# A change to a kernel

A Trainium2 kernel in raw Bass. Each change is traced through the code before it is run; then its result is given, and at the end why.

## The inputs

The reference program's inputs, by name, type and shape:

~~~text
x: float32 [64, 32, 512]
itok_B_0_15: int32 [64]
itok_B_6_15: int32 [64]
itok_Bx16_0_63: int32 [64, 16]
itok_B_207_1644: int32 [64]
L0_cond_weights: float32 [16, 32, 32]
L1_cond_base_weight: float32 [512, 512]
L1_cond_base_bias: float32 [512]
L1_cond_lora_A_w: float32 [32, 16, 512]
L1_cond_lora_B_w: float32 [32, 512, 16]
L2_cond_Wq: float32 [4096, 512]
L2_cond_Wk: float32 [1024, 512]
L2_cond_Wv: float32 [1024, 512]
L2_cond_Wo: float32 [512, 4096]
L2_cond_q_norm_w: float32 [128]
L2_cond_k_norm_w: float32 [128]
L2_cond_k_cache: float32 [64, 32, 8, 128]
L2_cond_v_cache: float32 [64, 32, 8, 128]
L3_cond_weights: float32 [16, 32, 32]
~~~

## The kernel

This version passes the check below. Parts that the changes do not touch are left out, as marked.

~~~python
from contextlib import ExitStack
import concourse.bass as bass
import numpy as np
from concourse import mybir
F32 = mybir.dt.float32
F32R = mybir.dt.float32r
I32 = mybir.dt.int32
ALU = mybir.AluOpType
ACT = mybir.ActivationFunctionType
B, C, T = 64, 32, 512
D, HQ, HK = 128, 32, 8
REP = HQ // HK
PAGES, PSIZE, NPP = 64, 32, 16
L = NPP * PSIZE
RANK, LORAS = 16, 32
CONDS = 16
P = 128
BT = P // C
# ... lines 19 to 24 stand in the diff
NU = B * HK
SPLIT_AT = 5
SPLIT_LAG = 4
FIRST_AT = {8: 0, 13: 1}
LAG = 3
# ... lines 30 to 36 stand in the diff
NEG = -1e30
TWO_PI = 2.0 * np.pi
C1 = 6.28125
C2 = float(np.float32(1.93500518798828125e-3))
C3 = float(np.float32(TWO_PI - 6.28125 - 1.93500518798828125e-3))
ROUND = 1.5 * 2.0 ** 23
PI_IN = float(np.nextafter(np.float32(np.pi), np.float32(0)))
def ge(eng, sem, val):
    if not isinstance(val, int) or val > 0:
        eng.wait_ge(sem, val)
def build(nc, x, cond_row, id_row, bt_row, idx_pages, seq_tok, seq_all, w0, w3, wb, bias,
          lora_a, lora_b, wqk, wv, wo, qn, kn, kT_cache, v_cache, ident_c, iota_c, row_c, invf_c,
          hmask_c, out):
    ctx = ExitStack()
    with ctx:
        def sb(name, shape, dt=F32):
            return ctx.enter_context(nc.sbuf_tensor(name, shape, dt))
# ... lines 54 to 57 left out
        qkT_d = nc.dram_tensor("qkT_d", (B, D, QKB, P), F32, kind="Internal").ap()
# ... lines 59 to 62 left out
        regA = sb("regA", [P, HQ * T])
        x2T_hi, x2T_lo = (rounded(f"x2T_{part}", atA, i * HC * NT * P, HC * NT * P)[:, :].rearrange("p (c n) -> p c n", c=HC)
                          for i, part in enumerate(("hi", "lo")))
        WSZ = H2 * T
        wo_hi, wo_lo = (rounded(f"wo_{part}", atA, i * WSZ, WSZ)[:, :] for i, part in enumerate(("hi", "lo")))
        wo_raw = regA[:, WSZ:2 * WSZ]
        KSZ, VSZ, OSZ = (NPP + 1) * HK * PSIZE, 4 * HK * D, VB * D
        KV = KSZ + VSZ + OSZ
        atK = -(-nc.sbuf_base // 32) * 32
        regK = sb("regK", [P, 2 * KV])
        k_sb = [regK[:, i * KV:i * KV + KSZ].rearrange("p (s h t) -> p s h t", s=NPP + 1, h=HK) for i in range(2)]
# ... lines 74 to 78 left out
        o3_parts = [rounded(f"o3_{part}", atK, KV + (2 + i) * H2 * P, H2 * P)[:, :] for i, part in enumerate(("hi", "lo"))]
        tabs = regK[:, KV:KV + 4 * NT * D].rearrange("p (k t d) -> p k t d", k=4, t=NT)
        at = [0]
        def inK(n):
            at[0] += n
            assert at[0] <= 2 * KV
            return regK[:, at[0] - n:at[0]]
        x2_sb = [inK(T) for _ in range(4)]
        wb_lo = rounded("wb_lo", atK, at[0], HC * T)[:, :]
        wb_sb = inK(HC * T)
        x_sb = [inK(T) for _ in range(4)]
        x1_sb = [inK(T) for _ in range(4)]
        x1T_sb = [inK(T) for _ in range(4)]
        bd0 = [inK(P) for _ in range(4)]
        a4 = [inK(BT * HC * RANK).rearrange("p (c n) -> p c n", c=HC) for _ in range(4)]
        b4 = [inK(T) for _ in range(4)]
# ... lines 95 to 101 stand in the diff
        def inC(n):
            at[0] += n
            assert at[0] <= CSZ
            return regC[:, at[0] - n:at[0]]
        def parts(name, n):
            at[0] += n
            assert at[0] <= CSZ
            return rounded(name, atC, at[0] - n, n)[:, :]
        w_hi = [parts(f"w_hi{i}", HC * T) for i in range(2)]
        w_raw = [regC[:, at[0] + i * HC * T:at[0] + (i + 1) * HC * T] for i in range(2)]
        w_lo = [parts(f"w_lo{i}", HC * T) for i in range(2)]
        t12 = [inC(T) for _ in range(4)]
        t1_sb = [t12[i].rearrange("p (h d) -> p h d", h=4) for i in range(2)]
        t2_sb = [t12[2 + i].rearrange("p (h d) -> p h d", h=4) for i in range(2)]
        trig = [regC[:, 4 * HC * T + i * NT * (D // 2):4 * HC * T + (i + 1) * NT * (D // 2)] for i in range(2)]
        wb_hi = rounded("wb_hi", atC, 4 * HC * T, HC * T)[:, :]
        qr_sb = [inC(T) for _ in range(4)]
        x1T_hi, x1T_lo = ([rounded(f"x1T_{part}{i}", atC, at[0] - 2 * T + (2 * k + i) * T, T)[:, :] for i in range(2)]
                          for k, part in enumerate(("hi", "lo")))
        st_sb = [inC(T) for _ in range(2)]
        sq_sb = inC(T)
        qn_sb = qr_sb[0].rearrange("p (k d) -> p k d", k=4)[:, 0:2, :]
        hmask = qr_sb[0][0:BT * RANK, 2 * P:3 * P]
        invf, seqi = qr_sb[0][:, 3 * P:3 * P + D // 2], qr_sb[0][:, 3 * P + D // 2:4 * P].bitcast(I32)
        idxi = qr_sb[1][:, 0:B * 4].bitcast(I32)
# ... lines 127 to 148 stand in the diff
        rowc = sb("rowc", [P, 1])
        seqt = sb("seqt", [P, NT], I32)
        pos = sb("pos", [P, NT])
        seqf = sb("seqf", [P, B])
        HD = D // 2
        ang, turns, red = (regK[:, KV + (i + 4) * NT * HD:KV + (i + 5) * NT * HD] for i in range(3))
# ... lines 155 to 161 stand in the diff
        ss = sb("ss", [P, 4, 4])
        sd = sb("sd", [P, 4, 4])
        rstd = sb("rstd", [P, 4, 4])
        epsc = sb("epsc", [P, 1])
        nmx = sb("nmx", [P, 4])
        rs = sb("rs", [P, 4])
        rinv = sb("rinv", [P, 4])
        warm = sb("warm", [P, 2])
        hold = sb("hold", [P, 4])
        S = [ctx.enter_context(nc.psum_tensor(f"S{i}", [P, 1024], F32)) for i in range(2)]
        bank4 = [ctx.enter_context(nc.psum_tensor(f"bank{i}", [P, 512], F32)) for i in range(4, 8)]
        bank = [S[0][:, 0:512], S[0][:, 512:1024], S[1][:, 0:512], S[1][:, 512:1024]] + [b[:, :] for b in bank4]
        pT, oP, yP = bank[4:6], bank[6], bank[7]
        S0 = 512 - 9 * PSIZE
        scores = [S[i][:, S0:S0 + KW] for i in range(2)]
# ... lines 177 to 183 left out
        s_ones, s_zero, s_zero3 = sem("s_ones"), sem("s_zero"), sem("s_zero3")
# ... lines 185 to 194 left out
        s_khi, s_klo = sem("s_khi"), sem("s_klo")
# ... lines 196 to 198 left out
        s_rot, s_qr, s_tq, s_qT = sem("s_rot"), sem("s_qr"), sem("s_tq"), sem("s_qT")
# ... lines 200 to 202 left out
        s_k = [sem(f"s_k{i}") for i in range(2)]
        s_v = [sem(f"s_v{i}") for i in range(2)]
        s_vs = [sem(f"s_vs{i}") for i in range(2)]
        s_qhi, s_qp = sem("s_qhi"), sem("s_qp")
        s_mask, s_qk, s_mx, s_exp, s_ri, s_p = (sem(f"s_{x}") for x in ("mask", "qk", "mx", "exp", "ri", "p"))
        s_ta, s_tb, s_evA, s_evB = sem("s_ta"), sem("s_tb"), sem("s_evA"), sem("s_evB")
        s_pv, s_po = sem("s_pv"), sem("s_po")
        s_ohi, s_oev, s_ost, s_ostst = sem("s_ohi"), sem("s_oev"), sem("s_ost"), sem("s_ostst")
        s_wo, s_x2r, s_x2y, s_x2yst = sem("s_wo"), sem("s_x2r"), sem("s_x2y"), sem("s_x2yst")
        s_o3 = [sem(f"s_o3{i}") for i in range(2)]
        s_xy = [sem(f"s_xy{i}") for i in range(2)]
        s_o3hi, s_o3lo, s_wo3, s_x3 = sem("s_o3hi"), sem("s_o3lo"), sem("s_wo3"), sem("s_x3")
        s_bd3 = [sem(f"s_bd3{i}") for i in range(2)]
        s_l3, s_out, s_outst = sem("s_l3"), sem("s_out"), sem("s_outst")
        LATE = 16 * 10
        KLOAD = 16 * (NPP + 2)
# ... lines 219 to 231 stand in the diff
                i, j, t = tile(i, j)
                sp.dma_start(x_sb[j], x[bass.ds(t, 1)].rearrange("a p n -> p (a n)")).then_inc(s_xin[j], 16)
            def load_b(i, j):
                i, j, t = tile(i, j)
                _, rows = nc.values_load_multi_w_load_instructions(
                    ids[0:1, bass.ds(t * BT, BT)], engines=SP, min_val=0, max_val=LORAS - 1)
                for b in range(BT):
                    sp.dma_start(b4[j][b * RANK:(b + 1) * RANK, :],
                                 lora_b[bass.ds(rows[b], 1)].rearrange("a r n -> r (a n)")).then_inc(s_bin[j], 16)
            for j in range(2):
                load_x(0, j)
            sp.dma_start(wb_sb, wb.rearrange("p c n -> p (c n)")).then_inc(s_wb, 16)
# ... lines 244 to 266 left out
            for dst, src in ((seqt[:], seq_tok), (invf, invf_c), (rowc[:], row_c), (qn_sb[:, 0, :], qn), (qn_sb[:, 1, :], kn),
                             (btab[:], bt_row), (iota[:], iota_c), (seqi, seq_all), (idxi, idx_pages), (w3_sb[:], w3)):
                sp.dma_start(dst, src).then_inc(s_late, 16)
            sp.wait_ge(s_late, LATE)
            for j in range(VB):
                for t in range(NT):
                    sp.wait_ge(s_vc, j * NT + t + 1)
                    sp.dma_start(v_d[:, t * P:(t + 1) * P, j, :].rearrange("r p d -> p r d"),
                                 st_sb[t % 2].rearrange("p (r d) -> p r d", r=REP)).then_inc(s_vst[t % 2], 16)
                sp.wait_ge(s_vp, (j + 1) * NT)
                sp.wait_ge(s_w, 16 * (2 + j))
                sp.dma_start(w_raw[j], wqk[j].rearrange("p c n -> p (c n)")).then_inc(s_w, 16)
            def load_pages(b, par, first=0, count=NPP):
                _, pages = nc.values_load_multi_w_load_instructions(
                    btab[0:1, bass.ds(b * NPP + first, count)], engines=SP, min_val=0, max_val=PAGES - 1)
# ... lines 282 to 290 stand in the diff
                for r in range(REP):
                    sp.dma_start(vo_sb[par][r * C:(r + 1) * C, :],
                                 v_d[r, bass.ds(b * C, C), :, :].rearrange("p j d -> p (j d)")).then_inc(s_vs[par], 16)
            sp.wait_ge(s_x2T, NT)
            for j in range(4):
                sp.wait_ge(s_x2st[j], 16 * (NT // 4))
            load_pages(0, 0)
            def store_qk(e, t):
                sp.wait_ge(s_qT, e * NT + t + 1)
                sp.dma_start(qkT_d[t * BT:(t + 1) * BT, :, bass.ds(e, 1), :].rearrange("b p a n -> p b (a n)"),
                             st_sb[t % 2].rearrange("p (b n) -> p b n", b=BT)).then_inc(s_qst[t % 2], 16)
            with sp.Fori(0, (QKB - 2) // 2) as ee:
                for k in range(2):
                    e = ee * 2 + k
                    for t in range(NT):
                        store_qk(e, t)
                        if t == NT - LAG:
                            sp.dma_start(w_raw[k],
                                         wqk[bass.ds(e + 2, 1)].rearrange("a p c n -> p (a c n)")).then_inc(s_w, 16)
            for t in range(NT):
                store_qk(QKB - 2, t)
            for t in range(NT):
                store_qk(QKB - 1, t)
                if t == 2:
# ... lines 315 to 325 stand in the diff
            sp.dma_start(wo_raw, wo[0]).then_inc(s_wo_in, 16)
            def group(g, first, last):
# ... lines 328 to 336 stand in the diff
                    sp.wait_ge(s_ost, g * BT + (k + 1))
# ... lines 338 to 344 stand in the diff
                        sp.wait_ge(s_x2y, g)
                        sp.dma_start(x2_d[bass.ds(g - 1, 1)].rearrange("a p n -> p (a n)"), x2r).then_inc(s_x2yst, 16)
                    if k == 1:
                        ge(sp, s_x2yst, g * 16)
                        sp.dma_start(x2r, x2_d[bass.ds(g, 1)].rearrange("a p n -> p (a n)")).then_inc(s_x2r, 16)
            group(0, True, False)
            with sp.Fori(1, NT - 1) as g:
# ... lines 352 to 358 stand in the diff
                sp.dma_start(o3_raw[i], oT_d[bass.ds(g, 1)].rearrange("a p b n -> p (a b n)")).then_inc(s_o3[i], 16)
            def load_xy(g, i):
                sp.dma_start(xy[i], x2_d[bass.ds(g, 1)].rearrange("a p n -> p (a n)")).then_inc(s_xy[i], 16)
            def store_out(g, i):
                sp.wait_ge(s_out, g + 1)
                sp.dma_start(out[bass.ds(g, 1)].rearrange("a p n -> p (a n)"), xy[i]).then_inc(s_outst, 16)
            for i in range(2):
                load_o(i, i)
            sp.wait_ge(s_x2y, NT)
            sp.dma_start(x2_d[NT - 1], x2r).then_inc(s_x2yst, 16)
            sp.wait_ge(s_x2yst, 16 * NT)
            for i in range(2):
                load_xy(i, i)
            sp.wait_ge(s_ostst, 16 * B)
# ... lines 373 to 390 left out
        def _(pool):
# ... lines 392 to 394 left out
            def pick(i, j):
                ge(pool, s_hmm, i * 4 - 3 + j)
                _, rows = nc.values_load_multi_w_load_instructions(
                    ids[0:1, bass.ds(i * 16 + 4 * j, BT)], engines=PL, min_val=0, max_val=LORAS - 1)
# ... lines 399 to 402 left out
            for j in range(4):
                pick(0, j)
            with pool.Fori(1, NT // 4) as i:
                for j in range(4):
                    pick(i, j)
            pool.wait_ge(s_x2T, NT)
            for j in range(4):
                pool.wait_ge(s_x2st[j], 16 * (NT // 4))
            def next_idx(b, k):
                nc.gpsimd.tensor_copy(idx[k][:], idx_all[:, bass.ds(b * 4, 4)]).then_inc(s_idx, 1)
            def gather_v(k, par, m):
# ... lines 414 to 421 stand in the diff
            next_idx(2, 2)
            pool.wait_ge(s_idx, 2)
            for m in range(4):
                gather_v(0, 0, m)
            def add_halves(e, t):
                pool.wait_ge(s_rot, e * NT + t + 1)
                ge(pool, s_tq, e * NT + t - 3)
                qv = qr_sb[t % 4].rearrange("p (h d) -> p h d", h=4)
                for lo, hi in ((0, HD), (HD, 0)):
                    nc.gpsimd.tensor_tensor(qv[:, :, lo:lo + HD], t1_sb[t % 2][:, :, lo:lo + HD],
                                            t2_sb[t % 2][:, :, hi:hi + HD], ALU.add).then_inc(s_qr, 1)
            for t in range(NT):
                add_halves(0, t)
# ... lines 435 to 456 stand in the diff
                        b = g * BT + (k + 2)
                        pool.wait_ge(s_idx, b + 1)
                        pool.wait_ge(s_po, g * (2 * BT) + 2 * (k + 1))
                        next_idx(b + 1, (k + 3) % 4)
# ... lines 461 to 471 stand in the diff
                step(0, u)
                if 2 <= u < 6:
                    gather_v(1, 1, u - 2)
            with pool.Fori(0, NT - 1) as g:
                for u in range(ROT, UG):
                    step(g, u)
                for u in range(ROT):
                    step(g + 1, u)
            for u in range(ROT, UG):
                step(NT - 1, u)
            pool.wait_ge(s_po, NU // 4)
# ... lines 483 to 485 left out
        def _(act):
            def pick(dst, table, tile, done):
                _, cs = nc.values_load_multi_w_load_instructions(
                    cond[0:1, bass.ds(tile * BT, BT)], engines=[mybir.EngineType.Activation], min_val=0, max_val=CONDS - 1)
                for b in range(BT):
                    at = slice(b * C, (b + 1) * C)
                    nc.scalar.copy(dst[at, at], table[at, bass.ds(cs[b], 1), :].rearrange("p a d -> p (a d)")).then_inc(done, 1)
            def x1_turned(i, j):
                i, j, t = tile(i, j)
                act.wait_ge(s_tx1, t + 1)
                nc.scalar.copy(x1T_sb[j], bank[4]).then_inc(s_x1T, 1)
                act.wait_ge(s_x1T, t + 1)
                nc.scalar.copy(x1T_hi[j % 2], x1T_sb[j]).then_inc(s_x1hi, 1)
# ... lines 499 to 501 left out
            def x2_turned(i, j):
                i, j, t = tile(i, j)
                act.wait_ge(s_tx2, t + 1)
                nc.scalar.copy(x2T_hi[:, :, bass.ds(t * P, P)],
                               bank[6 + j % 2].rearrange("p (c n) -> p c n", c=HC)).then_inc(s_x2T, 1)
                act.dma_start(x2_d[bass.ds(t, 1)].rearrange("a p n -> p (a n)"), x2_sb[j]).then_inc(s_x2st[j], 16)
            def split_w(block, k, c):
                if c == 0:
                    act.wait_ge(s_w, 16 * block + 16)
                at = slice(c * T, (c + 1) * T)
                nc.scalar.copy(w_hi[k][:, at], w_raw[k][:, at]).then_inc(s_whi, 1)
# ... lines 513 to 523 left out
            for dst, src in ((ident[:], ident_c), (hmask, hmask_c)):
                act.dma_start(dst, src).then_inc(s_const, 16)
            act.wait_ge(s_warm, 1)
            nc.scalar.copy(warm[:, 1:2], warm[:, 0:1])
# ... lines 528 to 534 left out
            for c in range(HC):
                nc.scalar.copy(wb_hi[:, c * T:(c + 1) * T], wb_sb[:, c * T:(c + 1) * T]).then_inc(s_wbhi, 1)
# ... lines 537 to 541 left out
            for j in range(VB):
                for t in range(NT):
                    u = j * NT + t
                    act.wait_ge(s_vp, u + 1)
                    ge(act, s_vst[t % 2], 16 * (u // 2))
                    nc.scalar.copy(st_sb[t % 2], bank[t % 4]).then_inc(s_vc, 1)
# ... lines 548 to 561 left out
            def evac(e, t):
                act.wait_ge(s_tq, e * NT + t + 1)
                ge(act, s_qst[t % 2], e * 128 + 16 * (t // 2))
                nc.scalar.copy(st_sb[t % 2].rearrange("p (b h s) -> p h b s", b=BT, h=4),
# ... lines 566 to 574 left out
                for t in range(NT):
                    squares(*ahead(e, t))
                    evac(e, t)
                    if 0 <= t - SPLIT_AT < HC:
                        split_w(e + (VB + 1), 1 - k, t - SPLIT_AT)
            block_qk(0, 0)
            with act.Fori(0, QKB // 2 - 1) as ee:
                block_qk(ee * 2 + 1, 1)
                block_qk(ee * 2 + 2, 0)
            def split_k(n, u, pair):
                b, h = u // HK % 2, u % HK
                if h == 0:
# ... lines 587 to 592 stand in the diff
                nc.scalar.activation(p, p, ACT.Exp, bias=nmx[:, u % 4:u % 4 + 1],
                                     scale=-1.0, accum_out=rs[:, u % 4:u % 4 + 1]).then_inc(s_exp, 1)
            def out_heads(g, u):
                q = (u - 4) // 4
                act.wait_ge(s_po, g * HK + (q + 1))
                if q % 2 == 0:
                    if q == 0:
                        ge(act, s_wo, g)
                    b = q // 2
                    nc.scalar.copy(oT_hi.rearrange("p (r n) -> p r n", n=P)[:, :, b * C:(b + 1) * C],
                                   oP.rearrange("p (r s) -> p r s", s=C)).then_inc(s_ohi, 1)
                else:
                    ge(act, s_ostst, g * (16 * BT) + 16 * (q // 2))
                    nc.scalar.copy(o_st, oP).then_inc(s_ost, 1)
            def split_wo(half, h, raw):
                if h == 0:
                    act.wait_ge(s_wo_in, 16 * half + 16)
                at = slice(h * T, (h + 1) * T)
                nc.scalar.copy(wo_hi[:, at], raw[:, at]).then_inc(s_wohi, 1)
            def step(g, u):
# ... lines 613 to 618 stand in the diff
                        exps(n + 2, u + 2)
                    if not (fixed and n == 0):
                        out_heads(g, u)
                act.wait_ge(s_ta, n + 1)
                ge(act, s_pv, n - 1)
                nc.scalar.copy(pT_sb[u % 2], pT[u % 2]).then_inc(s_evA, 1)
                if u % 4 == 3:
                    act.wait_ge(s_tb, g * HK + (u // 4 + 1))
                    ge(act, s_po, g * HK + u // 4)
                    for r in range(4):
                        rows = slice(r * C, (r + 1) * C)
                        last = nc.scalar.copy(pTo_sb[rows, r * P:(r + 1) * P], pT[0][rows, 0:P])
                    last.then_inc(s_evB, 1)
                if u % 4 and not (fixed and n + 2 >= NU):
                    exps(n + 2, u + 2)
            for t in range(NT):
# ... lines 635 to 640 stand in the diff
                if t == NT - 1:
                    exps(0, 0)
                    split_k(2, 2, 0)
                evac(QKB - 1, t)
            exps(1, 1)
# ... lines 646 to 652 stand in the diff
            with act.Fori(0, NT - 1) as g:
                for u in range(ROT, UG):
                    step(g, u)
                for u in range(ROT):
                    step(g + 1, u)
            for u in range(ROT, UG):
                step(NT - 1, u)
            out_heads(NT - 1, UG)
            def high(g, i):
                act.wait_ge(s_o3[i], (g - i) * 8 + 16)
                ge(act, s_wo3, g - 1)
                nc.scalar.copy(o3_hi[i].rearrange("p (r b s) -> p b r s", b=BT, s=C),
                               o3_raw[i].rearrange("p (b r s) -> p b r s", b=BT, s=C)).then_inc(s_o3hi, 1)
                ge(act, s_l3, g - 1)
# ... lines 667 to 678 left out
        def _(dve):
# ... lines 680 to 688 left out
            def x1_low(i, j):
                i, j, t = tile(i, j)
                dve.wait_ge(s_x1hi, t + 1)
                nc.vector.tensor_tensor(x1T_lo[j % 2], x1T_sb[j], x1T_hi[j % 2].bitcast(F32), ALU.subtract).then_inc(s_x1lo, 1)
            def own_rank(i, j):
                i, j, t = tile(i, j)
                dve.wait_ge(s_hmm, t + 1)
                nc.vector.tensor_tensor(hT[j][0:BT * RANK, :], bank[5][0:BT * RANK, 0:P], hmask, ALU.mult).then_inc(s_hT, 1)
            def add1(i, j):
                i, j, t = tile(i, j)
                dve.wait_ge(s_mm1, t + 1)
                ge(dve, s_x2st[j], i * 16)
                nc.vector.tensor_tensor(x2_sb[j], bank[2 + j % 2], x1_sb[j], ALU.add).then_inc(s_x2, 1)
            def x2_low(i, j):
                i, j, t = tile(i, j)
                at = bass.ds(t * P, P)
                dve.wait_ge(s_x2T, t + 1)
                nc.vector.tensor_tensor(x2T_lo[:, :, at], bank[6 + j % 2].rearrange("p (c n) -> p c n", c=HC),
                                        x2T_hi[:, :, at].bitcast(F32), ALU.subtract).then_inc(s_x2lo, 1)
            def split_w(block, k, c):
                dve.wait_ge(s_whi, block * HC + (c + 1))
                at = slice(c * T, (c + 1) * T)
                nc.vector.tensor_tensor(w_lo[k][:, at], w_raw[k][:, at], w_hi[k][:, at].bitcast(F32), ALU.subtract)\
                    .then_inc(s_wlo, 1)
            nc.vector.memset(warm[:], 0.0).then_inc(s_warm, 1)
            for j in range(4):
                nc.vector.memset(bd0[j], 0.0).then_inc(s_zero, 1)
                nc.vector.memset(hT[j][BT * RANK:BT * RANK + 1, :], 1.0).then_inc(s_ones, 1)
# ... lines 717 to 732 left out
            for c in range(HC):
                dve.wait_ge(s_wbhi, c + 1)
                at = slice(c * T, (c + 1) * T)
                nc.vector.tensor_tensor(wb_lo[:, at], wb_sb[:, at], wb_hi[:, at].bitcast(F32), ALU.subtract).then_inc(s_wblo, 1)
# ... lines 737 to 746 left out
            link(nc.vector.tensor_tensor(a3, pos[:, :].unsqueeze(2).to_broadcast([P, NT, HD]),
                                         invf[:, :].unsqueeze(1).to_broadcast([P, NT, HD]), ALU.mult))
            for k, turn in ((0, 0.0), (1, 0.25)):
                link(nc.vector.tensor_scalar(red, ang, 1.0 / TWO_PI, turn, ALU.mult, ALU.add))
                link(nc.vector.tensor_scalar(turns, red, ROUND, None, ALU.add))
                link(nc.vector.tensor_scalar(turns, turns, ROUND, None, ALU.subtract))
                link(nc.vector.scalar_tensor_tensor(out=red, in0=turns, scalar=-C1, in1=ang, op0=ALU.mult, op1=ALU.add))
                link(nc.vector.scalar_tensor_tensor(out=red, in0=turns, scalar=-C2, in1=red, op0=ALU.mult, op1=ALU.add))
                link(nc.vector.scalar_tensor_tensor(out=red, in0=turns, scalar=-C3, in1=red, op0=ALU.mult, op1=ALU.add))
# ... lines 756 to 760 left out
            for i in range(2):
                nc.vector.memset(mask[i][:, L:KW], 0.0)
            nc.vector.tensor_copy(seqf[:], seqi)
            nc.vector.memset(idx_all[:, B * 4:], 0.0)
            nc.vector.tensor_scalar(idx_all[:, 0:B * 4], idxi, float(PSIZE), rowc[:], ALU.mult, ALU.add).then_inc(s_idx0, 1)
            dve.wait_ge(s_sin, 2)
            sin3, cos3 = (trig[k].rearrange("p (t f) -> p t f", t=NT) for k in range(2))
            for k in range(2):
                for half, sign in ((0, 1.0), (HD, -1.0)):
                    w = qn_sb[:, k, half:half + HD].unsqueeze(1).to_broadcast([P, NT, HD])
                    nc.vector.tensor_tensor(tabs[:, 2 * k, :, half:half + HD], cos3, w, ALU.mult)
                    last = nc.vector.scalar_tensor_tensor(out=tabs[:, 2 * k + 1, :, half:half + HD], in0=sin3, scalar=sign,
                                                          in1=w, op0=ALU.mult, op1=ALU.mult)
            link(last)
            nc.vector.memset(epsc[:], EPS).then_inc(s_tab, 1)
            def rotate(e, t, k):
                n = e * NT + t
                dve.wait_ge(s_sd, n + 1)
                nc.vector.reciprocal(rstd[:, t % 4, :], sd[:, t % 4, :]).then_inc(s_rstd, 1)
                ge(dve, s_qr, n * 2 - 2)
                dve.wait_ge(s_rstd, n + 1)
                for m, dst in ((0, t1_sb), (1, t2_sb)):
                    for h in range(4):
                        last = nc.vector.scalar_tensor_tensor(
                            out=dst[t % 2][:, h, :], in0=bank[t % 4][:, h * D:(h + 1) * D], scalar=rstd[:, t % 4, h:h + 1],
                            in1=tabs[:, 2 * k + m, t, :], op0=ALU.mult, op1=ALU.mult)
                last.then_inc(s_rot, 1)
            def block_qk(e, buf, table):
                for t in range(NT):
# ... lines 790 to 795 stand in the diff
            def make_mask(b, par):
                nc.vector.tensor_scalar(mask[par][:, 0:L], iota[:], seqf[:, bass.ds(b, 1)], NEG, ALU.is_ge, ALU.mult)\
                    .then_inc(s_mask, 1)
# ... lines 799 to 805 stand in the diff
                dve.wait_ge(s_qk, n + 1)
                nc.vector.memset(hold[:, u % 4:u % 4 + 1], 0.0)
                nc.vector.tensor_tensor_reduce(
                    out=p_sb[u % 4], in0=scores[u % 2], in1=mask[u // HK % 2][:], scale=-SCALE, scalar=3e38,
                    op0=ALU.add, op1=ALU.min, accum_out=nmx[:, u % 4:u % 4 + 1]).then_inc(s_mx, 1)
            def inverse(n, u):
                dve.wait_ge(s_exp, n + 1)
                nc.vector.reciprocal(rinv[:, u % 4:u % 4 + 1], rs[:, u % 4:u % 4 + 1]).then_inc(s_ri, 1)
            def normalise(n, u):
                dve.wait_ge(s_ri, n + 1)
                p, j = p_sb[u % 4], u % 4
                nc.vector.tensor_scalar(po_sb[u // 4 % 2][:, j * C:(j + 1) * C], p[:, L:KW], rinv[:, j:j + 1], None, ALU.mult)
                nc.vector.tensor_scalar(p[:, 0:L], p[:, 0:L], rinv[:, j:j + 1], None, ALU.mult).then_inc(s_p, 1)
            def out_low(g, b):
                dve.wait_ge(s_ohi, g * BT + (b + 1))
                at = slice(b * C, (b + 1) * C)
                nc.vector.tensor_tensor(oT_lo.rearrange("p (r n) -> p r n", n=P)[:, :, at], oP.rearrange("p (r s) -> p r s", s=C),
                                        oT_hi.rearrange("p (r n) -> p r n", n=P)[:, :, at].bitcast(F32), ALU.subtract)\
                    .then_inc(s_oev, 1)
            def residual(g):
                dve.wait_ge(s_wo, g + 1)
                dve.wait_ge(s_x2r, g * 16 + 16)
                nc.vector.tensor_tensor(x2r, yP, x2r, ALU.add).then_inc(s_x2y, 1)
            def split_wo(half, h, lo, raw):
                dve.wait_ge(s_wohi, half * H2 + h + 1)
                at = slice(h * T, (h + 1) * T)
                nc.vector.tensor_tensor(lo[:, at], raw[:, at], wo_hi[:, at].bitcast(F32), ALU.subtract).then_inc(s_wolo, 1)
            def step(g, u, before):
                n = g * UG + u
                fixed = isinstance(n, int)
                if u % HK == 3 and not (fixed and n + HK >= NU):
                    make_mask(g * BT + (u // HK + 1), (u // HK + 1) % 2)
                if not (fixed and n + 1 >= NU):
                    inverse(n + 1, u + 1)
                if not (fixed and n + 2 >= NU):
                    masked_max(n + 2, u + 2, g * BT + (u + 2) // HK)
# ... lines 842 to 847 stand in the diff
                if before is not None and u == 6:
                    residual(before)
            block_qk(0, 0, 0)
            with dve.Fori(0, HK // 2 - 1) as ee:
                block_qk(ee * 2 + 1, 1, 0)
                block_qk(ee * 2 + 2, 0, 0)
            block_qk(HK - 1, 1, 0)
            block_qk(HK, 0, 1)
            block_qk(HK + 1, None, 1)
            split_k(1, 1)
            for u in range(2):
                masked_max(u, u, 0)
# ... lines 860 to 869 left out
            with dve.Fori(0, NT - 1) as g:
                for u in range(ROT, UG):
# ... lines 872 to 874 left out
            for u in range(ROT, UG):
                step(NT - 1, u, None)
            def low(g, i):
                dve.wait_ge(s_o3hi, g + 1)
                nc.vector.tensor_tensor(o3_lo[i].rearrange("p (r b s) -> p b r s", b=BT, s=C),
                                        o3_raw[i].rearrange("p (b r s) -> p b r s", b=BT, s=C),
                                        o3_hi[i].rearrange("p (r b s) -> p b r s", b=BT, s=C).bitcast(F32), ALU.subtract)\
# ... lines 882 to 904 left out
        def _(pe):
            def transposes(dst, src):
                for c in range(4):
                    last = nc.tensor.transpose(dst[:, c * P:(c + 1) * P], src[:, c * P:(c + 1) * P], ident[:])
                return last
            def mix0(i, j):
# ... lines 911 to 913 left out
                ge(pe, s_x1, t - 1)
                nc.tensor.matmul(bank[j % 2], bd0[j], x_sb[j], start=True, stop=True).then_inc(s_mm0, 1)
            def turn1(i, j):
                i, j, t = tile(i, j)
                pe.wait_ge(s_x1, t + 1)
                ge(pe, s_x1T, t)
                transposes(bank[4], x1_sb[j]).then_inc(s_tx1, 1)
            def base(i, j):
# ... lines 922 to 924 left out
                ge(pe, s_hT, t)
# ... lines 926 to 930 left out
                for c in range(HC):
                    rows, cols = slice(c * P, (c + 1) * P), slice(c * T, (c + 1) * T)
                    for m, (a, w) in enumerate(((x1T_hi, wb_hi), (x1T_hi, wb_lo), (x1T_lo, wb_hi))):
# ... lines 934 to 940 left out
            def turn2(i, j):
                i, j, t = tile(i, j)
                pe.wait_ge(s_x2, t + 1)
                ge(pe, s_x2lo, t - 1)
# ... lines 945 to 958 left out
            pe.wait_ge(s_ones, 4)
# ... lines 960 to 968 left out
            def project(t, k):
                for c in range(HC):
                    rows, cols = slice(t * P, (t + 1) * P), slice(c * T, (c + 1) * T)
                    for m, (a, w) in enumerate(((x2T_hi, w_hi), (x2T_hi, w_lo), (x2T_lo, w_hi))):
# ... lines 973 to 975 left out
            for j in range(VB):
                pe.wait_ge(s_wlo, (j + 1) * HC)
                for t in range(NT):
                    if j == 0:
                        pe.wait_ge(s_x2lo, t + 1)
                    ge(pe, s_vc, j * NT + t - 3)
                    project(t, j).then_inc(s_vp, 1)
            def project_qk(e, t, k):
                if t == 0:
                    pe.wait_ge(s_wlo, e * HC + (VB + 1) * HC)
                ge(pe, s_rot, e * NT + t - 3)
                project(t, k).then_inc(s_pj, 1)
            def turn_qk(e, t):
                pe.wait_ge(s_qr, e * (2 * NT) + 2 * t + 2)
                ge(pe, s_qT, e * NT + t - 1)
                transposes(bank[4 + t % 2], qr_sb[t % 4]).then_inc(s_tq, 1)
            def block_qk(e, k, last):
                for t in range(NT):
                    if t + LAG < NT:
                        project_qk(e, t + LAG, k)
                    elif not last:
# ... lines 997 to 1012 stand in the diff
                pe.wait_ge(s_p, n + 1)
                ge(pe, s_evA, n - 1)
                transposes(pT[u % 2], p_sb[u % 4]).then_inc(s_ta, 1)
                if u % 4 == 3:
                    pe.wait_ge(s_evA, n)
                    nc.tensor.transpose(pT[0][:, 0:P], po_sb[u // 4 % 2], ident[:]).then_inc(s_tb, 1)
            def values(g, u):
                n = g * UG + u
                b, j = u // HK % 2, u % 4
                if u % HK == 0:
                    pair = g * 2 + u // (2 * HK)
                    pe.wait_ge(s_v[b], pair * 64 + 64)
                    ge(pe, s_ost, g * BT + u // HK)
# ... lines 1026 to 1033 left out
                if j == 3:
# ... lines 1035 to 1037 left out
                    at = u // 4 % 2 * D
                    nc.tensor.matmul(oP, vo_sb[b][:, at:at + D], pTo_sb, start=False, stop=True).then_inc(s_po, 1)
            def split_product(dst, o, w, h, first, last):
                rows, cols = slice(h * P, (h + 1) * P), slice(h * T, (h + 1) * T)
                for m, (a, c) in enumerate(((0, 0), (0, 1), (1, 0))):
                    done = nc.tensor.matmul(dst, o[a][:, rows], w[c][:, cols], start=(first and m == 0), stop=(last and m == 2))
                return done
            def out_proj(g, h0, h1):
                if h0 == 0:
                    pe.wait_ge(s_oev, g * BT + BT)
                    pe.wait_ge(s_wolo, H2)
                for h in range(h0, h1):
                    last = split_product(yP, (oT_hi, oT_lo), (wo_hi, wo_lo), h, h == 0, h == H2 - 1)
                if h1 == H2:
                    last.then_inc(s_wo, 1)
            def step(g, u, before):
# ... lines 1054 to 1060 stand in the diff
                if u in WO_AT and WO_AT[u] < H2 and of is not None:
                    out_proj(of, WO_AT[u], WO_AT[(u + 1) % UG])
                if u > 0:
                    values(g, u - 1)
                elif not (fixed and n == 0):
                    values(g - 1, UG - 1)
                if u % 4 == 0:
                    turn_p(g, u)
            pe.wait_ge(s_vc, VB * NT)
            for t in range(LAG):
                project_qk(0, t, 0)
            block_qk(0, 0, False)
            with pe.Fori(0, QKB // 2 - 1) as ee:
# ... lines 1074 to 1080 stand in the diff
            with pe.Fori(0, NT - 1) as g:
                for u in range(ROT, UG):
                    step(g, u, None)
                for u in range(ROT):
                    step(g + 1, u, g)
            for u in range(ROT, UG):
                step(NT - 1, u, None)
            values(NT - 1, UG - 1)
            out_proj(NT - 1, WO_AT[0], H2)
            def out_proj3(g, i, first):
                pe.wait_ge(s_o3lo, g + 1)
                ge(pe, s_x3, g - 1)
# ... lines 1093 to 1109 left out
def kernel(x, itok_B_0_15, itok_B_6_15, itok_Bx16_0_63, itok_B_207_1644, L0_cond_weights, L1_cond_base_weight,
# ... lines 1111 to 1120 left out
    arrays = {
        "x": np.asarray(x).reshape(NT, P, T),
        "cond_row": np.asarray(itok_B_0_15).reshape(1, B),
        "id_row": np.asarray(itok_B_6_15).reshape(1, B),
        "bt_row": bt.reshape(1, B * NPP),
        "idx_pages": np.repeat(bt.reshape(B, 4, 4).transpose(2, 0, 1).reshape(4, B * 4), PSIZE, axis=0),
        "seq_tok": seq.reshape(NT, BT)[:, of_row].T,
        "seq_all": np.repeat(seq.reshape(1, B), P, axis=0),
# ... lines 1129 to 1139 left out
        "kT_cache": np.asarray(L2_cond_k_cache).transpose(0, 3, 2, 1).reshape(PAGES, D, HK * PSIZE),
        "v_cache": np.asarray(L2_cond_v_cache).reshape(PAGES * PSIZE, HK * D),
# ... lines 1142 to 1153 left out
    return np.asarray(r.results[0]["out"]).reshape(B, C, T)
~~~

## The check

Each version is built for the chip and then run in the instruction-level simulator with its race detector on. The run must end, and the outputs must be finite and agree with the reference within bounds. A version can fail by a data race, a semaphore race, a deadlock, NaN or inf, wrong values, a read of memory that it has not written, or a refusal by the build. The simulator fills memory that was never written with NaN and refuses most reads of bytes that still belong to an earlier tile.

## Change 1, to the kernel above

~~~diff
--- before.py
+++ after.py
@@ -19,6 +19,7 @@
 NT = B // BT
 HC = T // P
 KW = (NPP + 1) * PSIZE
+HW = 4 * P
 QKB = HQ // 4 + HK // 4
 VB = HK // 4
 UG = BT * HK
@@ -30,7 +31,6 @@
 ROT = 24
 H2 = HQ // 2
 WO_AT = {UG - 2: 0, UG - 1: 2, 0: 4, 1: 6, 2: 8, 3: 11, 4: 14, 5: H2}
-LOW = 11
 WO_SPLIT = 8
 SCALE = 1.0 / float(np.sqrt(D))
 EPS = 1e-6
@@ -95,7 +95,8 @@
         hT = [inK(P) for _ in range(4)]
         w0_sb = inK(CONDS * C).rearrange("p (k d) -> p k d", k=CONDS)
         la_sb = inK(LORAS * HC * RANK).rearrange("p (k n) -> p k n", k=LORAS)
-        CSZ = 27 * T + KW + 2 * P
+        ids = inK(B)[0:1, :].bitcast(I32)
+        CSZ = 30 * T + 224
         atC = -(-nc.sbuf_base // 32) * 32
         regC = sb("regC", [P, CSZ])
         at[0] = 0
@@ -127,22 +128,27 @@
         at[0] = 0
         q_sb = [inC(HK * P) for _ in range(2)]
         oT_hi = parts("oT_hi", H2 * P)
-        q_hi, q_lo = [parts("q_hi0", P)], [parts("q_lo0", P)]
-        k_hi, k_lo = zip(*([parts(f"{name}{i}", KW) for name in ("k_hi", "k_lo")] for i in range(2)))
+        q_hi, q_lo = [parts("q_hi0", HW)], [parts("q_lo0", HW)]
+        k_hi = [parts("k_hi0", KW)]
+        po_sb = [inC(P) for _ in range(2)]
+        assert at[0] <= 12 * T
+        at[0] = 12 * T
+        k_lo = [None, parts("k_lo1", KW)]
+        k_hi.append(parts("k_hi1", KW))
+        q_hi.append(parts("q_hi1", HW))
+        q_lo.append(parts("q_lo1", HW))
+        pTo_sb = inC(4 * P)
         o_st = inC(T)
         x2r = inC(T)
-        po_sb = [inC(P) for _ in range(2)]
         p_next = [inC(KW) for _ in range(3)]
         pT_sb = [inC(L) for _ in range(2)]
-        pTo_sb = inC(4 * P)
         oT_lo = parts("oT_lo", H2 * P)
-        at[0] = 27 * T
+        assert at[0] <= CSZ - 2 * KW
+        at[0] = CSZ - 2 * KW
         p_sb = [inC(KW)] + p_next
-        q_hi.append(parts("q_hi1", P))
-        q_lo.append(parts("q_lo1", P))
+        k_lo[0] = parts("k_lo0", KW)
         o3_hi, o3_lo = ((y, x) for x, y in zip((oT_hi, oT_lo), o3_parts))
         xy = [o_st, x2r]
-        ones = sb("ones", [P, P])
         mask = [sb(f"mask{i}", [P, KW]) for i in range(2)]
         ident = sb("ident", [P, P])
         iota = sb("iota", [P, L])
@@ -155,7 +161,6 @@
         idx_all = sb("idx_all", [P, (B + 1) * 4], I32)
         idx = [sb(f"idx{i}", [P, 4], I32) for i in range(4)]
         cond = sb("cond", [1, B], I32)
-        ids = sb("ids", [1, B], I32)
         btab = sb("btab", [1, B * NPP], I32)
         w3_sb = sb("w3_sb", [P, CONDS, C])
         bd3 = [pT_sb[i][:, 0:P] for i in range(2)]
@@ -219,13 +224,10 @@
         block = ctx.enter_context(nc.Block())
         def tile(i, j):
             return i + j // 4, j % 4, i * 4 + j
-        def k_low(engine, b, h, u, slots):
-            lo, hi = (k[u % 2].rearrange("p (s t) -> p s t", t=PSIZE)[:, slots, :] for k in (k_lo, k_hi))
-            return engine.tensor_tensor(lo, k_sb[b][:, slots, h, :], hi.bitcast(F32), ALU.subtract)
         @block.sync
         def _(sp):
             SP = [mybir.EngineType.SP]
-            for dst, src in ((cond[:], cond_row), (ids[:], id_row)):
+            for dst, src in ((cond[:], cond_row), (ids, id_row)):
                 sp.dma_start(dst, src).then_inc(s_ids, 16)
             sp.dma_start(w0_sb, w0).then_inc(s_w0, 16)
             def load_x(i, j):
@@ -282,9 +284,10 @@
                 for n in range(count):
                     sp.dma_start(k_sb[par][:, first + n, :, :].rearrange("p h t -> p (h t)"),
                                  kT_cache[bass.ds(pages[n], 1)].rearrange("a p n -> p (a n)")).then_inc(s_k[par], 16)
-            def load_own(b, par):
+            def load_own_k(b, par):
                 sp.dma_start(k_sb[par][:, NPP, :, :].rearrange("p h t -> p (h t)"),
                              qkT_d[bass.ds(b, 1), :, HK:QKB, :].rearrange("a p e n -> p (a e n)")).then_inc(s_k[par], 16)
+            def load_q(b, par):
                 sp.dma_start(q_sb[par][:, :],
                              qkT_d[bass.ds(b, 1), :, 0:HK, :].rearrange("a p e n -> p (a e n)")).then_inc(s_k[par], 16)
             def load_own_v(b, par):
@@ -315,11 +318,13 @@
                     for j in range(2):
                         sp.wait_ge(s_vst[j], 16 * VB * NT // 2)
                     sp.wait_ge(s_qst[0], 16 * ((QKB - 1) * NT // 2 + 1))
-                    load_own(0, 0)
+                    load_own_k(0, 0)
+                    load_q(0, 0)
                     load_own_v(0, 0)
                 if 4 <= t < 12:
                     load_pages(1, 1, (t - 4) * 2, 2)
-            load_own(1, 1)
+            load_own_k(1, 1)
+            load_q(1, 1)
             load_own_v(1, 1)
             for j in range(2):
                 sp.wait_ge(s_qst[j], 16 * QKB * NT // 2)
@@ -328,9 +333,10 @@
                 for k in range(BT):
                     b = g * BT + (k + 2)
                     if not (last and k >= 2):
-                        sp.wait_ge(s_qp, g * UG + HK * (k + 1))
-                        load_own(b, k % 2)
+                        sp.wait_ge(s_qp, g * (2 * BT) + 2 * (k + 1))
+                        load_q(b, k % 2)
                         sp.wait_ge(s_klo, g * UG + HK * (k + 1))
+                        load_own_k(b, k % 2)
                         load_pages(b, k % 2)
                         sp.wait_ge(s_po, g * (2 * BT) + 2 * (k + 1))
                         load_own_v(b, k % 2)
@@ -338,7 +344,7 @@
                     sp.dma_start(oT_d[bass.ds(g, 1), :, k, :].rearrange("a p n -> p (a n)"), o_st).then_inc(s_ostst, 16)
                     if last and k == 2:
                         sp.wait_ge(s_klo, NU - HK)
-                        sp.wait_ge(s_qp, NU - HK)
+                        sp.wait_ge(s_qp, (NU - HK) // 4)
                         sp.wait_ge(s_po, NU // 4 - 2)
                         sp.dma_start(wo3_raw, wo[1]).then_inc(s_wo_in, 16)
                     if k == 0 and not first:
@@ -352,7 +358,7 @@
                 group(g, False, False)
             group(NT - 1, False, True)
             sp.wait_ge(s_klo, NU)
-            sp.wait_ge(s_qp, NU)
+            sp.wait_ge(s_qp, NU // 4)
             sp.wait_ge(s_po, NU // 4)
             sp.wait_ge(s_ostst, 16 * 3 * BT)
             def load_o(g, i):
@@ -414,8 +420,6 @@
                 nc.gpsimd.indirect_dma_start(
                     out=v_sb[par][:, m, :], out_offset=None, in_=v_cache,
                     in_offset=bass.IndirectOffsetOnAxis(ap=idx[k][:, m:m + 1], axis=0)).then_inc(s_v[par], 16)
-            nc.gpsimd.memset(ones[:], 1.0).then_inc(s_ones, 1)
-            pool.wait_ge(s_ones, 5)
             pool.wait_ge(s_idx0, 1)
             next_idx(0, 0)
             next_idx(1, 1)
@@ -435,22 +439,8 @@
             with pool.Fori(1, QKB - 1) as e:
                 for t in range(NT):
                     add_halves(e, t)
-            def split_q(n, u, pair):
-                b, h = u // HK % 2, u % HK
-                if h == 0:
-                    pool.wait_ge(s_k[b], pair * KLOAD + KLOAD)
-                ge(pool, s_qk, n - 1)
-                q = q_sb[b][:, h * P:(h + 1) * P]
-                nc.gpsimd.tensor_tensor(q_hi[u % 2], q, ones[:], ALU.mult).then_inc(s_qhi, 1)
-                pool.wait_ge(s_qhi, n + 1)
-                nc.gpsimd.tensor_tensor(q_lo[u % 2], q, q_hi[u % 2].bitcast(F32), ALU.subtract)
-                pool.wait_ge(s_khi, n + 1)
-                k_low(nc.gpsimd, b, h, u, slice(LOW, NPP + 1)).then_inc(s_qp, 1)
             def step(g, u):
-                n = g * UG + u
-                fixed = isinstance(n, int)
-                if not (fixed and n + 4 >= NU):
-                    split_q(n + 4, u + 4, g * 2 + (u + 4) // (2 * HK))
+                fixed = isinstance(g, int)
                 k, m = (u - 10) // HK, (u - 10) % HK
                 if m < 4 and not (fixed and not 2 <= g * BT + k + 2 < B):
                     if m == 0:
@@ -461,11 +451,6 @@
                     gather_v((k + 2) % 4, k % 2, m)
             for t in range(NT):
                 add_halves(QKB - 1, t)
-                if t in (NT - 4, NT - 2):
-                    u = (t - (NT - 4)) // 2
-                    split_q(u, u, 0)
-            for u in range(2, 4):
-                split_q(u, u, 0)
             pool.wait_ge(s_tq, QKB * NT)
             nc.gpsimd.memset(pTo_sb, 0.0).then_inc(s_ones, 1)
             for u in range(ROT):
@@ -587,6 +572,12 @@
                     act.wait_ge(s_k[b], pair * KLOAD + KLOAD)
                 ge(act, s_qk, n - 1)
                 nc.scalar.copy(k_hi[u % 2].rearrange("p (s t) -> p s t", t=PSIZE), k_sb[b][:, :, h, :]).then_inc(s_khi, 1)
+            def split_q(m, u, pair):
+                b, h = u // HK % 2, u % HK
+                if h == 0:
+                    act.wait_ge(s_k[b], pair * KLOAD + KLOAD)
+                ge(act, s_qk, m * 4 - 4)
+                nc.scalar.copy(q_hi[u // 4 % 2], q_sb[b][:, h * P:h * P + HW]).then_inc(s_qhi, 1)
             def exps(n, u):
                 act.wait_ge(s_mx, n + 1)
                 p = p_sb[u % 4]
@@ -613,6 +604,8 @@
                 n = g * UG + u
                 fixed = isinstance(n, int)
                 if not (fixed and n + 4 >= NU):
+                    if u % 4 == 0:
+                        split_q(g * (UG // 4) + (u // 4 + 1), u + 4, g * 2 + (u + 4) // (2 * HK))
                     split_k(n + 4, u + 4, g * 2 + (u + 4) // (2 * HK))
                 if u % 4 == 0:
                     if not (fixed and n + 2 >= NU):
@@ -635,6 +628,8 @@
                 if t + LAG < NT:
                     squares(QKB - 1, t + LAG)
                 if t in FIRST_AT:
+                    if FIRST_AT[t] == 0:
+                        split_q(0, 0, 0)
                     split_k(FIRST_AT[t], FIRST_AT[t], 0)
                 if t == NT - LAG:
                     nc.scalar.activation(warm[:, 1:2], warm[:, 0:1], ACT.Exp)
@@ -646,7 +641,7 @@
             split_k(3, 3, 0)
             for u in range(ROT):
                 if u == 3:
-                    act.wait_ge(s_ones, 6)
+                    act.wait_ge(s_ones, 5)
                 step(0, u)
                 if 0 <= u - WO_SPLIT < H2:
                     split_wo(0, u - WO_SPLIT, wo_raw)
@@ -790,6 +785,7 @@
                     rotate(e, t, table)
                     if buf is None and t == NT - 4:
                         make_mask(0, 0)
+                        split_q(0, 0)
                         split_k(0, 0)
                     if 0 <= t - SPLIT_AT - SPLIT_LAG < HC and buf is not None:
                         split_w(e + (VB + 1), 1 - buf, t - SPLIT_AT - SPLIT_LAG)
@@ -799,7 +795,13 @@
             def split_k(n, u):
                 b, h = u // HK % 2, u % HK
                 dve.wait_ge(s_khi, n + 1)
-                k_low(nc.vector, b, h, u, slice(0, LOW)).then_inc(s_klo, 1)
+                lo, hi = (k[u % 2].rearrange("p (s t) -> p s t", t=PSIZE) for k in (k_lo, k_hi))
+                nc.vector.tensor_tensor(lo, k_sb[b][:, :, h, :], hi.bitcast(F32), ALU.subtract).then_inc(s_klo, 1)
+            def split_q(m, u):
+                b, h, i = u // HK % 2, u % HK, u // 4 % 2
+                dve.wait_ge(s_qhi, m + 1)
+                nc.vector.tensor_tensor(q_lo[i], q_sb[b][:, h * P:h * P + HW], q_hi[i].bitcast(F32), ALU.subtract)\
+                    .then_inc(s_qp, 1)
             def masked_max(n, u, b):
                 if u % HK == 0:
                     dve.wait_ge(s_mask, b + 1)
@@ -842,6 +844,8 @@
                 if not (fixed and n + 1 >= NU):
                     normalise(n + 1, u + 1)
                 if not (fixed and n + 4 >= NU):
+                    if u % 4 == 0:
+                        split_q(g * (UG // 4) + (u // 4 + 1), u + 4)
                     split_k(n + 4, u + 4)
                 if u % HK == 4:
                     out_low(g, u // HK)
@@ -997,16 +1001,18 @@
                         project_qk(e + 1, t + LAG - NT, 1 - k)
                     turn_qk(e, t)
                     if last and t == NT - LAG:
-                        score(0, 0)
-            def score(n, u):
+                        score(0, 0, 0)
+            def score(n, u, m):
                 pe.wait_ge(s_klo, n + 1)
-                pe.wait_ge(s_qp, n + 1)
+                if u % 4 == 0:
+                    pe.wait_ge(s_qp, m + 1)
                 ge(pe, s_mx, n - 1)
+                head = slice(u % 4 * P, (u % 4 + 1) * P)
                 halves = (slice(0, 9 * PSIZE), slice(9 * PSIZE, KW))
-                for m, (q, k) in enumerate(((q_hi, k_hi), (q_hi, k_lo), (q_lo, k_hi))):
+                for i, (q, k) in enumerate(((q_hi, k_hi), (q_hi, k_lo), (q_lo, k_hi))):
                     for at in halves:
-                        last = nc.tensor.matmul(scores[u % 2][:, at], q[u % 2], k[u % 2][:, at],
-                                                start=(m == 0), stop=(m == 2))
+                        last = nc.tensor.matmul(scores[u % 2][:, at], q[u // 4 % 2][:, head], k[u % 2][:, at],
+                                                start=(i == 0), stop=(i == 2))
                 last.then_inc(s_qk, 1)
             def turn_p(g, u):
                 n = g * UG + u
@@ -1054,7 +1060,7 @@
                 n = g * UG + u
                 fixed = isinstance(n, int)
                 if not (fixed and n + 2 >= NU):
-                    score(n + 2, u + 2)
+                    score(n + 2, u + 2, g * (UG // 4) + (u + 2) // 4)
                 if u % 4:
                     turn_p(g, u)
                 of = g if u >= UG - 2 else before
@@ -1074,7 +1080,7 @@
                 block_qk(ee * 2 + 1, 1, False)
                 block_qk(ee * 2 + 2, 0, False)
             block_qk(QKB - 1, 1, True)
-            score(1, 1)
+            score(1, 1, 0)
             pe.wait_ge(s_qT, QKB * NT)
             for u in range(ROT):
                 step(0, u, None)
~~~

### Trace

1. Hunks in order.
   - Constants: `HW = 4 * P` (512) added, `LOW` removed.
   - `ids` moves into regK through `inK(B)`; `CSZ` becomes 30*512+224 = 15584.
   - regC attention layout rebuilt; q_hi/q_lo widen to 512; `ones` and the separate `ids` tensor go.
   - `k_low` helper goes; the `ids` DMA destination becomes an AP.
   - SP: `load_own` splits into `load_own_k` and `load_q`; `s_qp` targets change from per head to per four heads.
   - Pool: `ones` memset and its wait go; `split_q` goes.
   - ACT: new `split_q` copies into q_hi, and the `s_ones` target becomes 5.
   - DVE: `split_k` covers all 17 slots; new `split_q` writes q_lo and increments `s_qp`.
   - PE: `score` takes m, waits `s_qp` when u%4==0 and slices a head.

2. Is the regK placement of `ids` legal? The inK running sum is 2048, 4096, 6144, 8192, 10240, 10752, 11776, 13824, 14336, 14848, 16896, then 16960 ≤ 17408. tabs covers 8704..16896 and ends exactly where `ids` begins. The v half of slot 1 probably covers it later (the view lines are left out), through the par 1 gather. That gather runs on Pool in `step(0, 2..5)`, after `pool.wait_ge(s_x2T, NT)`. SP's `load_b` reads feed b4 and so precede x2. Closed.

3. SBUF bytes. regA 65536, regK 69632 and regC 62336 make 197504. Masks 4352, ident 512 and iota 2048 bring 204416. With small tensors padded to 32 B: rowc 32, seqt 64, pos 64, seqf 256, idx_all 1056, idx 128, cond 256, btab 4096, w3_sb 2048, ss/sd/rstd 192, and six small ones 192. The total is 212800. The Trainium skill's SBUF page gives about 208 KiB usable, which is 212992. It fits, though only narrowly, counting only printed tensors.

4. regC layout in fp32 columns:
   - q_sb 0..2048, oT_hi ..4096, q_hi0 ..4608, q_lo0 ..5120, k_hi0 ..5664, po_sb ..5920 (≤ 6144).
   - From 6144: k_lo1 ..6688, k_hi1 ..7232, q_hi1 ..7744, q_lo1 ..8256, pTo ..8768, o_st ..9280, x2r ..9792, p_sb1-3 ..11424, pT ..12448, oT_lo ..14496.
   - 15584-1088 = 14496, so the assert holds exactly. Then p_sb0 ..15040 and k_lo0 ..15584.

   The earlier phase holds w_hi 0..4096, w_raw/w_lo[0] 4096..6144, [1] 6144..8192, t12 8192..10240, qr ..12288, st ..13312, sq ..13824.

5. Do the first splits destroy live weights? Block 9 runs with k=1, so w_lo[0] served block 8. ACT at t=8 writes q_hi0 and k_hi0 into w_lo[0]; its previous `evac` waited `s_tq` ≥ 9*16+8, later in PE order than every block 8 projection. At t=13 ACT writes k_hi1 over w_lo[1], which block 9 uses. `project_qk(9, 15)` is issued at t=12 before `turn_qk(9, 12)`, and ACT's `evac(9, 12)` waited `s_tq` ≥ 157. The Trainium skill's TensorE page says matmuls complete in program order, so those reads are over. DVE's k_lo1 follows `s_khi` ≥ 2. k_lo0 and p_sb0 lie above 13824, unused before.

6. Later overlays. p_sb1 (9792..10336) covers t2[1] and qr0. `masked_max(1)` waits `s_qk` ≥ 2, and `score(1, 1, 0)` follows all of PE's block 9, whose last `turn_qk` waited `s_qr` for Pool's adds. q_lo1 reaches 8256, into t1[0]: DVE waits `s_qhi` ≥ 2, which ACT raises after `evac(9, 15)`. pTo over t1 is guarded by `pool.wait_ge(s_tq, QKB * NT)`. x2r is loaded after `s_ost` ≥ 2. All ordered.

7. pT_sb[1] is 11936..12448 and st_sb[0] is 12288..12800. The store of (9, 14) reads st_sb[0] by DMA, and ACT writes pT_sb[1] in `step(0, 1)`. Is the store finished? No ACT wait covers it: `evac(9, 14)` only waits for the t=12 store. SP waits the full `s_qst`, yet ACT depends on what follows only at `split_wo`, u=8.

   The old layout had oT_lo at 10976..13024 over the same st buffers, written by DVE `out_low(0, 0)` at u=4, also before u=8. No printed `s_qst` wait orders that write, so one likely stands among left-out lines; DVE 860 to 869, just before and around its first steps, is the likely place. If it stands before `step(0, 0)`, then `normalise(1)` → `s_p` ≥ 2 → `turn_p` → `s_ta` ≥ 2 covers ACT's write too. If it stands at u between 1 and 4, this would be a race. Those lines are not printed; this stays the main open risk.

8. oT_lo now also covers sq (13312..13824). ACT's last square precedes its `s_ohi` increments in its in-order queue, and DVE waits `s_ohi`. Closed.

9. Counts for q. m runs 0, then one per u%4==0 with n+4 < 512, giving 1+127 = 128 = `NU // 4`. First trips: m=0 at t=8 has `ge` value -4, skipped; m=1 has 0, skipped, and writes the other slot. Middle, g=3, u=28: m=32, slot (32//4)%2 = 0, b=0, h=0, pair 8, wait `s_qk` ≥ 124. Group 30 ends at score 123, which is count 124, so slot reuse is safe for q_hi, and for q_lo through `s_qhi`. PE at u=30 calls `score` with m = g*8+8 and waits m+1. Agreed.

10. Loads. Each batch still gives `s_k` 16+1+1 DMAs = 288 = KLOAD. `load_q` for batch b waits `s_qp` ≥ g*8+2(k+1), both halves of b-2. ACT has passed both `s_k` waits by then, because its split for h=4 follows `split_k` for h=0. So no early increment can satisfy an older wait. `load_own_k` and pages wait `s_klo`; DVE read k_sb after ACT through `s_khi`. The final group's 126 equals (512-8)/4.

11. Deadlock? ACT step n needs `s_qk` ≥ n for `split_q`, weaker than the existing `split_k(n+4)` need of n+3. `score(4m)` is issued in PE step 4m-2, and its q is made in step 4m-4. Initially DVE at t=12 waits on ACT at t=8, which needs only stores through t=2 and pages. No cycle.

12. Pool and `s_ones`: DVE gives 4 and the pTo memset 1, so ACT's 5 is exact; PE's early 4 cannot be met by Pool, whose memset follows `s_tq`. Removing Pool's `s_qk` waits exposes gather_v, but `s_tq` and `s_po` still guard it. Pool no longer touches q or k.

13. Operands: ACT and DVE write q_hi and q_lo in full through `parts` before PE reads them; stationary slices are 128 columns, moving ones 288 and 256, and the PSUM halves are unchanged. Head h sits at columns h*128, so a copy of 512 from h=0 or 4 stays inside 1024.

14. Weighing: counts, slots and space close. The riskiest new access is ACT's pT_sb[1] write over st_sb[0]. The chain `s_p` → `s_ta` would close it given a DVE wait ahead of its steps, and the old oT_lo overlay shows an order must already exist before u=4. No certain fault is printed, so a pass is expected, with a data race as the main alternative.

Verdict before the run: it passes the check (chance of passing: 73 in 100).

### Result

The version failed with a data race.

~~~text
RaceCondition: Single-core race (core 0)
WRITE(regC) without proper synchronization with prior op READ(regC) that updates s_qst0 to 1280, but this WRITE only waited on s_qst0 >= 1264. The prior op is SDMA packets on HWDGE queue of SP (qSPDynamicHW) engines 0,1,2,3,4,5,6,7,8,9,10,11,12,13,14,15 (#339 on engine 0).
Prior Instruction I-1771 :  SP DMACopy wait:S[s_qT]>=159 out=[dt.float32@qkT_d_set+9176192:[[1280, 128], [163840, 4], [1, 128]]] in=[dt.float32@regC_set+12288:[[15584, 128], [128, 4], [1, 128]]] queue=qSPDynamicHW mode=Copy oob_is_err=True cce_op=AluOpType.bypass single_packet=False ant_dge_precooked=True  update:S[s_qst0]+=16
Current Instruction I-7488 : ACT TensorCopy wait:S[s_ta]>=2 out=[dt.float32@regC_set+11936:[[15584, 128], [1, 512]]] in=[dt.float32@bank5_set:[[512, 128], [1, 512]]]  update:S[s_evA]++1
~~~

## Trying a fix

Step 7 found it. I-7488 writes `pT_sb[1]` at 11936 while I-1771, the (9, 14) store, reads `st_sb[0]` at 12288. The race message puts the write's known count at 1264 and the store's completion at 1280. ACT needs the full `s_qst` counts before `step(0, 1)`.

~~~diff
--- before.py
+++ after.py
@@ -641,4 +641,7 @@
             split_k(3, 3, 0)
             for u in range(ROT):
+                if u == 1:
+                    for j in range(2):
+                        act.wait_ge(s_qst[j], 16 * QKB * NT // 2)
                 if u == 3:
                     act.wait_ge(s_ones, 5)
~~~

The count 16*10*16//2 is 1280, the last value of each store semaphore, so both stores have finished reading before `pT_sb[1]` is written. `s_ohi` then also covers the `oT_lo` write over both buffers. SP issues those stores after `s_qT`, which ACT has already raised, so no cycle arises. No space is added. The remaining risk is another overlay of the new regC or regK layout, in left-out lines, that this race hid. Chance of passing: 80 in 100.

The patched version passed the check.

The run confirms that the added waits remove the race under the check; the patched version was not run on a chip. The wait on `s_qst[0]` cures the fault, but "ACT needs the full `s_qst` counts" is too broad: `pT_sb[1]` ends at 12448 and `st_sb[1]` begins at 12800. The second wait is more order than this copy needs, and `step(0, 1)` can no longer overlap those last stores. No run tested one wait alone.

## Why change 1 failed

A compute engine may overwrite a buffer that a DMA reads only after an order that follows the full completion increment of that DMA, or of a later DMA on the same queue and SDMA engines; the Trainium skill's DMA page says that only the full count shows the transfer to be complete. `s_qT` shows only that the store may be issued. Before the change placement protected ACT's copy: `pT_sb[1]` sat at 9952 to 10464, clear of both st buffers. A chip could therefore store probabilities' columns into `qkT_d`; how often is not run.

The trace in hindsight. Step 7 reached the exact pair and said correctly that "No ACT wait covers it". It inferred that the old `oT_lo` overlay needed an order before u=4, probably in DVE lines 860 to 869, and left both cases open: ahead of DVE's `step(0, 0)` it would also reach ACT's copy at u=1, and at u between 1 and 4 there would be a race. Protection of a write at u=4 says nothing about one three steps earlier, as step 7 itself noted.

The printed lines pointed to the fault: the printed lines of the chain `normalise` → `s_p` → `turn_p` → `s_ta` contain no `s_qst` wait, and PE's `pe.wait_ge(s_qT, QKB * NT)` does not show that SP's DMAs have read the buffers. The lines left out could still have held a wait; the message shows that none reached ACT's copy at u=1. The finding should have carried the verdict; step 14 let an inferred wait outweigh it.

The recounts of regC columns, bytes, `s_qp` and `s_k` in the other steps hold. The patched version still places `oT_lo` (12448 to 14496) over the st buffers. Its printed lines now order that write: ACT waits for both counts at u=1, and DVE's `out_low` waits for the `s_ohi` that ACT raises later.

To carry over. When a layout change moves a buffer onto the source of an in-flight DMA store, find an order that follows that store's full completion increment and reaches the first engine write over those bytes; a wait known only to protect another overlay at a later step does not show this.
